# A change to a kernel

A Trainium2 kernel in raw Bass. Each change is traced through the code before it is run; then its result is given, and at the end why.

## The inputs

From the reference program:

~~~python
kernel_name = 'mk_prb_d4_jaxref_r8_e63c30'
~~~

The reference program's inputs, by name, type and shape:

~~~text
L0_attn_x: float32 [4, 1024, 128]
L0_attn_W: float32 [128, 128]
L0_attn_bias: float32 [128]
L0_ffn_W_r: float32 [128, 128]
L0_ffn_W_k: float32 [128, 128]
L0_ffn_W_v: float32 [128, 128]
L0_ffn_mu_r: float32 [128]
L0_ffn_mu_k: float32 [128]
L1_attn_qkv: float32 [128, 3, 16, 64]
L1_attn_out_w: float32 [16, 64, 128]
L1_attn_rpe_bias: float32 [16, 256]
L1_ffn_gate_w: float32 [128, 8]
L1_ffn_gate_b: float32 [8]
L1_ffn_w1: float32 [8, 128, 512]
L1_ffn_b1: float32 [8, 512]
L1_ffn_w2: float32 [8, 512, 128]
L1_ffn_b2: float32 [8, 128]
L1_ffn_ln_g: float32 [128]
L1_ffn_ln_b: float32 [128]
L2_attn_Wq: float32 [128, 128]
L2_attn_Wk: float32 [128, 128]
L2_attn_Wv: float32 [128, 128]
L2_attn_Wo: float32 [128, 128]
L2_ffn_router_w: float32 [128, 8]
L2_ffn_router_b: float32 [8]
L2_ffn_w1: float32 [8, 128, 512]
L2_ffn_b1: float32 [8, 512]
L2_ffn_w2: float32 [8, 512, 128]
L2_ffn_b2: float32 [8, 128]
L2_ffn_ow1: float32 [128, 512]
L2_ffn_ob1: float32 [512]
L2_ffn_ow2: float32 [512, 128]
L2_ffn_ob2: float32 [128]
L3_attn_conv_w: float32 [128, 1, 3]
L3_attn_maa_x: float32 [128]
L3_attn_maa_w: float32 [128]
L3_attn_maa_k: float32 [128]
L3_attn_maa_v: float32 [128]
L3_attn_maa_r: float32 [128]
L3_attn_maa_g: float32 [128]
L3_attn_maa_w1: float32 [128, 160]
L3_attn_maa_w2: float32 [5, 32, 128]
L3_attn_time_decay: float32 [128]
L3_attn_decay_w1: float32 [128, 64]
L3_attn_decay_w2: float32 [64, 128]
L3_attn_Wr: float32 [128, 128]
L3_attn_Wk: float32 [128, 128]
L3_attn_Wv: float32 [128, 128]
L3_attn_Wg: float32 [128, 128]
L3_attn_Wo: float32 [128, 128]
L3_attn_ln_w: float32 [128]
L3_attn_ln_b: float32 [128]
L3_attn_gate_w: float32 [128, 128]
L3_attn_gate_b: float32 [128]
L3_ffn_W_r: float32 [128, 128]
L3_ffn_W_k: float32 [128, 128]
L3_ffn_W_v: float32 [128, 128]
L3_ffn_mu_r: float32 [128]
L3_ffn_mu_k: float32 [128]
~~~

## The kernel

This version passes the check below. Parts that the changes do not touch are left out, as marked.

~~~python
import concourse.bass as bass
from concourse import mybir
from contextlib import ExitStack
import numpy as np
F32 = mybir.dt.float32
BF16 = mybir.dt.bfloat16
U32 = mybir.dt.uint32
I32 = mybir.dt.int32
ALU = mybir.AluOpType
ACT = mybir.ActivationFunctionType
AX = mybir.AxisListType
P = 128
B, T = 4, 1024
N = B * T
NT = N // P
TT = T // P
CH = 512
CT = CH // P
# ... lines 19 to 23 left out
    def sb(self, name, shape, dt=F32):
        return self.ctx.enter_context(self.nc.sbuf_tensor(f"{self.tag}_{name}", shape, dt))
# ... lines 26 to 35 left out
def load_columns(sp, sem, dst, src, lo=0, hi=None):
    hi = hi or src.shape[1]
    cuts = list(range(lo, hi, 2048)) + [hi]
# ... lines 39 to 41 left out
def constants(nc, G, wts, first, small, tab, late):
    ph = Phase(nc, "init")
# ... lines 44 to 46 left out
    H, S = 16, 256
# ... lines 48 to 50 left out
    t1, t2, rest, dist, zero = (WB[:, n * 1280:n * 1280 + w] for n, w in enumerate((K + T, T, T, T, T)))
    rpe, slopes = small
    tail, qtail = (late.enter_context(nc.sbuf_tensor("tab_" + n, [H, 6, T], BF16)) for n in ("tail", "qtail"))
    with nc.Block() as block:
        @block.sync
        def _(sp):
            lo, n = rpe
            sp.dma_start(G["WA"][0:H, lo:lo + n + 1], wts[0][0:H, lo:lo + n + 1]).then_inc(small_in, 16)
# ... lines 59 to 62 left out
        def _(pool):
            pool.iota(dist, [[-1, T]], base=T // 2, channel_multiplier=0, allow_small_or_imprecise_dtypes=True)
            pool.memset(zero, 0.0)
            pool.memset(t1[:, 0:K], -30000.0).then_inc(blank, 1)
            pool.memset(G["ident"][:, :], 0.0).then_inc(made, 1)
# ... lines 68 to 73 left out
            pool.affine_select(out=G["ident"][:, :], in_=G["ident"][:, :], compare_op=ALU.not_equal, fill=1.0,
                               base=0, pattern=[[-1, P]], channel_multiplier=1).then_inc(made, 1)
            pool.affine_select(out=G["tri"][:, :], in_=G["tri"][:, :], compare_op=ALU.is_ge, fill=0.0,
                               base=0, pattern=[[1, P]], channel_multiplier=-1).then_inc(made, 1)
# ... lines 78 to 106 left out
def layernorm(nc, G, tag, loads=None):
    ph = Phase(nc, tag)
    X, XNT = G["X"], G["XNT"]
    stats = ph.sb("stats", [P, NT, 6])
    mean, half, sq, m2, var, sd, rstd = (ph.sb(n, [P, NT]) for n in ("mean", "half", "sq", "m2", "var", "sd", "rstd"))
    XR = G["XR"]
# ... lines 113 to 119 left out
    with nc.Block() as block:
# ... lines 121 to 125 left out
        def _(dve):
# ... lines 127 to 130 left out
            def moments(h):
                cut = slice(h * H, (h + 1) * H)
# ... lines 133 to 142 left out
            def inverse(h):
                cut = slice(h * H, (h + 1) * H)
# ... lines 145 to 163 left out
        def _(act):
            def deviation(h):
                cut = slice(h * H, (h + 1) * H)
# ... lines 167 to 176 left out
        def _(pe):
            for c in range(NT // CT):
# ... lines 179 to 181 left out
                for k in range(CT):
                    ins = pe.transpose(pst[c % NB][:, k * P:(k + 1) * P], XR[:, c * CT + k, :], G["ident"][:, :])
                ins.then_inc(tr_done, 1)
    ph.end()
def channel_mix(nc, G, tag, wr, wk, wv, mu_r, mu_k, attn=None):
    ph = Phase(nc, tag)
    X, XNT = G["X"], G["XNT"]
# ... lines 189 to 200 left out
        ph.sem(n) for n in names)
    def tokens(c, by):
        return XNT[:, c // 2, by + c % 2 * CH:by + (c % 2 + 1) * CH]
    with nc.Block() as block:
        @block.vector
        def _(dve):
# ... lines 207 to 227 left out
            def add(c):
                dve.wait_ge(tr_done, c + 1)
                rows = X[:, c * CT:(c + 1) * CT, :]
                dve.tensor_tensor(rows, rows, pst[c % NV][:, :].rearrange("p (k d) -> p k d", k=CT), ALU.add).then_inc(x_done, 1)
# ... lines 232 to 259 left out
        def _(pe):
# ... lines 261 to 278 left out
            def turn(c):
# ... lines 280 to 283 left out
                for k in range(CT):
                    ins = pe.transpose(pst[c % NV][:, k * P:(k + 1) * P], delta[:, s, k * P:(k + 1) * P], G["ident"][:, :])
# ... lines 286 to 300 left out
def attention(nc, G, tag, wq_all, wk_all, wv_all, wo_all, tab, scale, w1, w2, trips, sp_extra, pool_extra):
    ph = Phase(nc, tag)
    X, XNT, XR = G["X"], G["XNT"], G["XR"]
    HG = 2
    D = P // HG
    first_trip, end_trip = trips
    TRIPS = end_trip - first_trip
    NG = 2 * TRIPS
    IT = NG * B
# ... lines 310 to 314 left out
    chunk_at = {key: k for k, key in enumerate(chunks)}
    turn_at = {key: k for k, key in enumerate(turns)}
# ... lines 317 to 321 left out
    PT = ph.sb("PT", [P, 4, T])
    S_low = w1.rearrange("p (n t) -> p n t", n=4)
    S_high = XR[:, :, :].rearrange("p (n k) d -> p n (k d)", n=4)
    V = [w2[:, s * T:(s + 1) * T].rearrange("p (j d) -> p j d", j=TT) for s in range(2)]
    mU = [w2[:, (2 + s) * T:(3 + s) * T] for s in range(2)]
# ... lines 327 to 330 left out
    pO = ph.ps("O")
    pP = ph.ps("P")
# ... lines 333 to 338 left out
        ph.sem(n) for n in ("tps", "tsba", "tsbd", "pvps", "osb", "yps", "xsb"))
# ... lines 340 to 361 left out
    with nc.Block() as block:
# ... lines 363 to 415 left out
        def _(pe):
# ... lines 417 to 427 left out
            def evacuated(it, job):
                if job == 0:
                    pe.wait_ge(v_sb, it * 2 + 2)
                elif job in (1, 2):
                    pe.wait_ge(q_sb, it * 2 + 2 + job)
                elif job == 3:
                    pe.wait_ge(k_sb, it * 2 + 3)
                elif job == 4:
# ... lines 436 to 447 left out
            def scores(it, b, i, c):
# ... lines 449 to 454 left out
                lo, hi = span(i0, c)
                for u in range(HG):
                    k = chunk_at[i0, c, u]
                    half = slice(u * D, (u + 1) * D)
                    pe.wait_ge(s_sb, at * R + k + 1)
                    pe.matmul(pS[k % NB][:, 0:hi - lo], Qf[half, b0 % 2, i0 * P:(i0 + 1) * P], Kf[half, b0 % 2, lo:hi],
                              start=True, stop=True).then_inc(s_ps, 1)
            def turn(it, i, u):
                pe.wait_ge(n_sb, it * U + i * HG + u + 1)
                for c in range(i // CT + 1):
                    k = turn_at[i, u, c]
                    pe.wait_ge((t_sb_a, t_sb_d)[k % 2], it * HALF + k // 2 + 1)
                    lo, hi = span(i, c)
                    for j in range(lo // P, hi // P):
                        ins = pe.transpose(pT[k % 2][:, j * P - lo:(j + 1) * P - lo], soft(i, u)[:, j * P:(j + 1) * P],
                                           G["ident"][:, :])
                    ins.then_inc(t_ps, 1)
            def values(it, s, i):
# ... lines 473 to 479 left out
                for j in range(i + 1):
                    for u in range(HG):
                        half = slice(u * D, (u + 1) * D)
                        ins = pe.matmul(pO[half, i % CT * P:(i % CT + 1) * P], V[s][:, j, half],
                                        PT[:, i % 2 * HG + u, j * P:(j + 1) * P], start=(j == 0), stop=(j == i))
# ... lines 485 to 514 left out
            for job in range(6):
                if job in (1, 2):
                    pe.wait_ge(q_sb, job)
                elif job in (3, 4):
                    pe.wait_ge(k_sb, job - 2)
                elif job == 5:
# ... lines 521 to 525 left out
            pe.wait_ge(v_sb, IT * 2 + 2)
            for j in range(2):
                output(IT, 0, j)
        @block.scalar
        def _(act):
# ... lines 531 to 537 left out
            def exponentials(it, i):
                at, _, i0 = ahead(it, 0, i)
                for u in range(HG):
                    n = i0 * HG + u
                    act.wait_ge(s_sb, NB + at * R + chunk_at[i0, i0 // CT, u] + 1)
                    act.activation(soft(i0, u), soft(i0, u), ACT.Exp, bias=nmax[:, n:n + 1], scale=-1.0,
                                   accum_out=rsum[:, n:n + 1]).then_inc(p_sb, 1)
            def copies(it, i, u):
                for c in range(i // CT + 1):
                    k = turn_at[i, u, c]
                    if k % 2 == 0:
                        lo, hi = span(i, c)
                        act.wait_ge(t_ps, it * R + k + 1)
                        act.copy(PT[:, i % 2 * HG + u, lo:hi], pT[0][:, 0:hi - lo]).then_inc(t_sb_a, 1)
            def empty(it, s, c):
                act.wait_ge(pv_ps, it * TT + CT * (c + 1))
                act.copy(mU[s][:, c * CH:(c + 1) * CH], pO[:, :]).then_inc(o_sb, 1)
# ... lines 555 to 578 left out
        def _(dve):
# ... lines 580 to 582 left out
            def bias(g2, gp, b, i, c):
# ... lines 584 to 590 left out
                L = length(i0)
                lo, hi = span(i0, c)
                first, end = L - 1 - lo, L - hi - 1
                for u in range(HG):
# ... lines 595 to 598 left out
                    start = 3.0e38
# ... lines 600 to 603 left out
                    dve.tensor_tensor_reduce(out=soft(i0, u)[:, lo:hi], in0=pS[k % NB][:, 0:hi - lo],
                                             in1=tb[:, table, u, first:(end if end >= 0 else None):-1], scale=-1.0,
                                             scalar=start, op0=ALU.add, op1=ALU.min, accum_out=peak).then_inc(s_sb, 1)
            def copies(it, i, u):
                for c in range(i // CT + 1):
                    k = turn_at[i, u, c]
                    if k % 2:
                        lo, hi = span(i, c)
                        dve.wait_ge(t_ps, it * R + k + 1)
                        dve.tensor_copy(PT[:, i % 2 * HG + u, lo:hi], pT[1][:, 0:hi - lo]).then_inc(t_sb_d, 1)
# ... lines 614 to 626 left out
                    copies(it, i, 0)
                    inverse(it, i + 1)
                    if i in OUT:
                        add(it, (b - 1) % B, OUT[i])
                    if PROJECT.get(i) in (0, 1):
                        project_q(it + 1, 1 - s, PROJECT[i])
                    copies(it, i, 1)
                    for c in range(2):
                        bias(g2, gp, b, i + LEAD, c)
            dve.sem_inc(s_sb, NB)
            dve.sem_inc(t_sb_d, 1)
            for half in range(2):
                project_q(0, 0, half)
            for i in range(LEAD):
                bias(0, 0, 0, i, 0)
            inverse(0, 0)
            loops(dve, body)
            for j in range(2):
                add(IT, B - 1, j)
    ph.end()
def alibi_attention(nc, G, V9, qstack, kstack, w1, w2, ybuf, R):
    ph = Phase(nc, "a2")
    HU = V9.shape[2]
    IT = V9.shape[1]
    HW = HU // 2
    SR = qstack.shape[1]
    MR = SR - 6
    ROW = (slice(0, SR), slice(64, 64 + SR))
    NS = 3
# ... lines 656 to 666 stand in the diff
    minus, res = w2[0:ROWS, 3 * CH:3 * CH + P], w2[0:ROWS, 3 * CH + P:3 * CH + 2 * P]
    mrow = ph.sb("mrow", [ROWS, 3, P], BF16)
    OT = w2[:, CH:3 * CH].rearrange("p (c t) -> p c t", c=2)
    rinv = ph.sb("rinv", [P, 2, CT, HU])
    SB = 3
    pS = [ph.ps(f"S{i}") for i in range(SB)]
    pE = [ph.ps(f"E{i}", (P, 2, CH)) for i in range(2)]
    pO = ph.ps("O")
    sunits = [(i, 0) for i in (3, 2, 1, 0, 4, 5, 6, 7)] + [(i, 1) for i in (7, 6, 5, 4)]
# ... lines 676 to 681 stand in the diff
    zeroed, consts, cleared = ph.sem("zeroed"), ph.sem("consts"), ph.sem("cleared")
    stack_in = [ph.sem(f"stackin{s}") for s in range(NS)]
    mrow_in = [ph.sem(f"mrowin{s}") for s in range(NS)]
    ring_in, ring_out, m_part, m_row = (ph.sem(n) for n in ("ringin", "ringout", "mpart", "mrow"))
    e_ps, e_sb, weighed, o_sb, r_inv = (ph.sem(n) for n in ("eps", "esb", "weighed", "osb", "rinvs"))
    def ahead(it, n):
        at, k = (it + 2, n - LEAD) if n >= LEAD else (it + 1, n + LEAD)
        return (at, k) if at < IT else None
    ring = {}
    def take(*use):
        ring[use] = len(ring)
    for k in range(STEPS):
        for u in range(HU):
            take("s", 0, k, u)
    for k in range(LEAD):
        for u in range(HU):
            take("s", 1, k, u)
        if k == 0:
            take("m", 0)
    for it in range(IT):
        for n in range(STEPS):
# ... lines 703 to 711 stand in the diff
    take("o", IT - 1, 1)
    with nc.Block() as block:
# ... lines 714 to 727 stand in the diff
                pool.wait_ge(m_part, it * 3 + 1)
                pool.tensor_tensor(res, minus, mrow[:, 0, :], ALU.subtract).then_inc(m_part, 1)
                pool.wait_ge(m_part, it * 3 + 2)
                pool.tensor_copy(mrow[:, 1, :], res).then_inc(m_part, 1)
                pool.wait_ge(m_part, it * 3 + 3)
                pool.tensor_tensor(mrow[:, 2, :], res, mrow[:, 1, :], ALU.subtract).then_inc(m_row, 1)
                if it == 0:
                    pool.wait_ge(R["stored"], 16 * R["stores"])
                for t in range(it * NT // IT, (it + 1) * NT // IT):
                    place = bass.IndirectOffsetOnAxis(ap=R["place"][:, t:t + 1], axis=0)
                    pool.indirect_dma_start(out=G["X"][:, t, :], out_offset=None, in_=ybuf[:, :], in_offset=place,
                                            compute_op=ALU.add).then_inc(R["gathered"], 16)
        @block.sync
        def _(sp):
            def load(it):
                s, h = it % NS, it * HU
                for half in range(2):
                    for dst, src in ((QS, qstack), (KS, kstack)):
                        sp.dma_start(dst[s][ROW[half], :, :], bass.AP(src.tensor, (h + half) * SR * T,
                                                                      [[T, SR], [2 * SR * T, HW], [1, T]]))\
                          .then_inc(stack_in[s], 16)
            def maxima(it):
                s = it % NS
                for a in range(3):
                    if a < 2:
                        sp.wait_ge(m_part, it * 3 + (1, 3)[a])
                    else:
                        sp.wait_ge(m_row, it + 1)
                    for half in range(2):
# ... lines 757 to 762 left out
            for it in range(IT - 1):
                maxima(it + 1)
                if it + NS < IT:
                    sp.wait_ge(e_ps, (it + 1) * EQ)
                    load(it + NS)
            for s in range(NS):
                uses = len(range(s, IT, NS))
                sp.wait_ge(stack_in[s], uses * LOADS)
                sp.wait_ge(mrow_in[s], uses * ROW_IN)
        @block.tensor
        def _(pe):
            def first(it, k, pair):
                i, c = sunits[k]
                s = it % NS
                if k == 0 and pair == 0:
                    pe.wait_ge(stack_in[s], (it // NS + 1) * LOADS)
                n = min((c + 1) * CH, (i + 1) * P) - c * CH
                at = ring["s", it, k, 2 * pair]
                for half in range(2):
                    pe.wait_ge(ring_out, at + half + 1)
                    ins = pe.matmul(pS[(at + half) % SB][:, 0:n], QS[s][ROW[half], pair, i * P:(i + 1) * P],
                                    KS[s][ROW[half], pair, c * CH:c * CH + n], start=True, stop=True)
                    ins.then_inc(ring_in, 1)
            def turn_maxima(it):
                at = ring["m", it]
                pe.wait_ge(ring_out, max(at, SB + ring["s", it, STEPS - 1, HU - 1]) + 1)
                pe.transpose(pS[at % SB][0:ROWS, 0:P], mx[:, it % NS, :, :, :].rearrange("p h w t -> p (h w t)"),
                             G["ident"][:, :]).then_inc(ring_in, 1)
            def second(it, q):
                c, j = eunits[q // 2]
                s = it % NS
                if q == 0:
                    pe.wait_ge(mrow_in[s], (it // NS + 1) * ROW_IN)
                pe.wait_ge(e_sb, it * EQ + q + 1)
                off = max(0, j * P - c * CH)
                diag = j >= c * CT
                for half in range(2):
# ... lines 800 to 807 stand in the diff
                if j == 0 and it + c:
                    pe.wait_ge(o_sb, 2 * it + c)
# ... lines 810 to 816 stand in the diff
                at = ring["o", it, c]
                pe.wait_ge(o_sb, 2 * it + c + 1)
                pe.wait_ge(ring_out, at + 1)
                for t in range(CT):
                    ins = pe.transpose(pS[at % SB][:, t * P:(t + 1) * P], OT[:, c, t * P:(t + 1) * P], G["ident"][:, :])
# ... lines 822 to 828 stand in the diff
            for k in range(LEAD):
                for pair in range(2):
                    first(1, k, pair)
                if k == 0:
# ... lines 833 to 855 stand in the diff
            def exponentials(it, q):
# ... lines 857 to 863 stand in the diff
                    act.wait_ge(ring_in, ring["o", it - 1, c] + 1)
                act.copy(OT[:, c, :], pO[:, :]).then_inc(o_sb, 1)
            act.sem_inc(e_sb, 2)
            act.wait_ge(cleared, 1)
# ... lines 868 to 876 stand in the diff
        @block.vector
        def _(dve):
            def maximum(it, k):
                i, c = sunits[k]
                s = it % NS
                n = min((c + 1) * CH, (i + 1) * P) - c * CH
                for u in range(HU):
                    at = ring["s", it, k, u]
                    peak = mx[:, s, u % 2, u // 2, i:i + 1]
                    before = mx2[:, s, u % 2, u // 2, i - CT:i - CT + 1]
                    dve.wait_ge(ring_in, at + 1)
                    if c < i // CT:
                        dve.tensor_reduce(before, pS[at % SB][:, 0:n], AX.X, ALU.max).then_inc(ring_out, 1)
                    else:
                        if at >= 2:
                            dve.wait_ge(ring_out, SB + at - 1)
                        dve.tensor_tensor_reduce(out=masked[:, at % 2, 0:n], in0=pS[at % SB][:, 0:n], in1=maskq[:, CH - n:CH], scale=1.0,
                                                 scalar=before if c else -3.0e38, op0=ALU.add, op1=ALU.max,
                                                 accum_out=peak).then_inc(ring_out, 1)
            def rows(it):
                at = ring["m", it]
                dve.wait_ge(ring_in, at + 1)
                if it:
                    dve.wait_ge(m_row, it)
                dve.tensor_scalar(minus, pS[at % SB][0:ROWS, 0:P], -1.0, None, ALU.mult).then_inc(ring_out, 1)
            def normalise(it, c):
                at = ring["o", it, c]
                v = pS[at % SB][:, :].rearrange("p (t u d) -> p t u d", t=CT, u=HU)
                dve.wait_ge(ring_in, at + 1)
                dve.reciprocal(rinv[:, c, :, :], v[:, :, :, 8]).then_inc(r_inv, 1)
                dve.wait_ge(r_inv, 2 * it + c + 1)
# ... lines 908 to 914 stand in the diff
                maximum(1, k)
                if k == 0:
                    rows(0)
            for it in range(IT):
# ... lines 919 to 927 stand in the diff
            normalise(IT - 1, 1)
    ph.end()
def alibi_out(nc, G, wo, R):
    ph = Phase(nc, "a2o")
    X = G["X"]
    mix = G["XR"][:, :, :].rearrange("p a b -> p (a b)").rearrange("p (i t c) -> p i t c", i=4 * B, t=TT)
    rows = ph.sb("rows", [P, 2, CT, 4, 32])
    mT = ph.sb("mT", [P, 2, CH])
    pT = [ph.ps(f"T{i}") for i in range(2)]
    pY = [ph.ps(f"Y{i}") for i in range(2)]
    r_sb, t_ps, t_sb, y_ps, y_sb = (ph.sem(n) for n in ("rsb", "tps", "tsb", "yps", "ysb"))
    chunks = NT // CT
    with nc.Block() as block:
        @block.tensor
        def _(pe):
            def turn(c):
                if c >= 2:
                    pe.wait_ge(t_sb, c - 1)
                pe.wait_ge(r_sb, c + 1)
                for j in range(CT):
                    ins = pe.transpose(pT[c % 2][:, j * P:(j + 1) * P],
                                       rows[:, c % 2, j, :, :].rearrange("p g d -> p (g d)"), G["ident"][:, :])
                ins.then_inc(t_ps, 1)
            turn(0)
            for c in range(chunks):
                if c + 1 < chunks:
                    turn(c + 1)
                pe.wait_ge(t_sb, c + 1)
                if c >= 2:
# ... lines 957 to 969 left out
        def _(dve):
            def gather(c):
# ... lines 972 to 974 left out
                dve.tensor_copy(rows[:, c % 2, :, :, :].rearrange("p t g d -> p g t d"),
# ... lines 976 to 985 left out
def moe_route(nc, G, gw, gb, R):
    ph = Phase(nc, "f1r")
    XNT, XR = G["XNT"], G["XR"]
    E, W, TL = 8, R["width"], R["tiles"]
# ... lines 990 to 1005 left out
    pL, pC, pD, pE = (ph.ps(n) for n in ("L", "C", "D", "E"))
    const, own, bias_sb, bias_ps, lg_ps, both_sb, cnt_ps, dif_sb, ex_sb = (
        ph.sem(n) for n in ("const", "own", "biassb", "biasps", "lgps", "bothsb", "cntps", "difsb", "exsb"))
    ends_sb, ends_ps, past_sb, eid_ps, rows_out = (
        ph.sem(n) for n in ("endssb", "endsps", "pastsb", "eidps", "rowsout"))
    flat = "p n e -> p (n e)"
    with nc.Block() as block:
        @block.sync
        def _(sp):
            sp.dma_start(R["rows"].rearrange("(n p) d -> p n d", p=P), XR[:, :, :]).then_inc(rows_out, 16)
# ... lines 1016 to 1021 left out
        def _(pool):
            pool.memset(zrows[:, :], 0.0).then_inc(const, 1)
            pool.iota(io[:, :, :], [[0, NT], [1, E]], base=0, channel_multiplier=0,
                      allow_small_or_imprecise_dtypes=True).then_inc(const, 1)
            pool.iota(steps[:, :, :], [[0, E], [P, NT]], base=0, channel_multiplier=0,
                      allow_small_or_imprecise_dtypes=True).then_inc(const, 1)
            pool.iota(tile_io[:, :], [[1, TL]], base=0, channel_multiplier=0,
# ... lines 1029 to 1032 left out
        def _(pe):
            pe.wait_ge(bias_sb, 1)
            pe.matmul(pE[:, 0:E], G["ones"][0:E, :], dg[:, :], start=True, stop=True).then_inc(bias_ps, 1)
# ... lines 1036 to 1044 left out
            for k in range(2):
                ins = pe.matmul(pE[0:E, k:k + 1], ends[:, k, :], part[:, :], start=True, stop=True)
# ... lines 1047 to 1050 left out
        def _(act):
            act.wait_ge(dif_sb, 1)
            act.activation(ex[:, :], dif[:, :], ACT.Exp).then_inc(ex_sb, 1)
        @block.vector
        def _(dve):
# ... lines 1056 to 1060 left out
            dve.tensor_scalar(dg[:, :], G["ident"][0:E, 0:E], gb, None, ALU.mult).then_inc(bias_sb, 1)
            dve.wait_ge(bias_ps, 1)
            chain(dve.tensor_copy(gbr[:, :], pE[:, 0:E]))
# ... lines 1064 to 1106 left out
            chain(dve.tensor_copy(ends_e[:, :], pE[0:E, 0:2]))
            dve.tensor_scalar(from_end[:, :], tile_io[:, :], ends_e[:, 0:1], None, ALU.is_ge).then_inc(past_sb, 1)
            chain(dve.tensor_scalar(from_first[:, :], tile_io[:, :], ends_e[:, 1:2], None, ALU.is_ge))
# ... lines 1110 to 1114 left out
def moe_tiles(nc, G, w12, b2, R):
    ph = Phase(nc, "f1t")
# ... lines 1117 to 1133 left out
        ph.sem(n) for n in ("wok", "bok", "xps", "xsb", "up", "gelu", "down", "sumsb", "ysb", "spreadps", "spreadsb"))
    with nc.Block() as block:
# ... lines 1136 to 1161 left out
        def _(pe):
            def turn(t):
# ... lines 1164 to 1167 left out
                pe.transpose(pX[t % 2][:, :], xs[:, t, 0:P], G["ident"][:, :]).then_inc(x_ps, 1)
# ... lines 1169 to 1185 left out
            for half in range(2):
                for e in range(4):
                    ins = pe.matmul(pU[half][:, e * P:(e + 1) * P], G["ident"][0:8, 4 * half + e:4 * half + e + 1].to_broadcast([8, P]),
# ... lines 1189 to 1236 left out
def routing(nc, G, layer):
    W, TL = P + 1, 2 * NT + 8
    def sb(name, shape, dt):
        return layer.enter_context(nc.sbuf_tensor("f1" + name, shape, dt))
# ... lines 1241 to 1243 left out
    R["rows"] = nc.dram_tensor("f1_rows", [N, P], F32).ap()
# ... lines 1245 to 1250 left out
def dispatch(R):
    ring, ring_in, sent = R["ring"], R["ring_in"], R["sent"]
    def fetch(sp):
        for k in range(2 * NT):
            if k >= 3:
                sp.wait_ge(sent[k % 3], 16 * (k // 3))
            sp.dma_start(ring[:, k % 3, 0:P], R["rows"][k % NT * P:(k % NT + 1) * P, :]).then_inc(ring_in[k % 3], 16)
# ... lines 1258 to 1280 left out
def moe_join(nc, G, rows, R):
    ph = Phase(nc, "f1j")
# ... lines 1283 to 1289 left out
        ph.sem(n) for n in ("rowsin", "st", "mv", "sd", "rs", "sh", "on", "g", "x"))
    wide = [P, CT, P]
    with nc.Block() as block:
        @block.sync
        def _(sp):
            sp.dma_start(lng[:, :], bass.AP(rows.tensor, 0, [[0, P], [1, P]])).then_inc(rows_in, 16)
            sp.dma_start(lnb[:, :], bass.AP(rows.tensor, P, [[0, P], [1, P]])).then_inc(rows_in, 16)
            sp.wait_ge(rows_in, 32)
        @block.scalar
        def _(act):
            for c in range(NT // CT):
                cols = slice(c * CT, (c + 1) * CT)
# ... lines 1302 to 1317 left out
        def _(dve):
# ... lines 1319 to 1327 left out
            for c in range(NT // CT):
                cols = slice(c * CT, (c + 1) * CT)
# ... lines 1330 to 1342 left out
def front(nc, G, rw, rb, w1, b1, w2, b2, ow1, ob1, ow2, rows, buf, ybuf, wq, wk, wv, V9, qstack, kstack, scale, R):
    ph = Phase(nc, "f2")
    X, XNT, XR = G["X"], G["XNT"], G["XR"]
    E, FC, CAP = 8, 4, 160
# ... lines 1347 to 1350 left out
    def carve(n):
        lo, used[0] = used[0], used[0] + n
        return G["WA"][:, lo:lo + n]
# ... lines 1354 to 1367 left out
        ph.sb(n, [P, NT]) for n in ("eid", "rank", "valid", "inval", "spare", "slot", "scf", "gaf", "tmp"))
    sc_i, ga_i = ph.sb("sci", [P, NT], U32), R["place"]
    NP = 4
    parts = ph.sb("parts", [P, NP, 3, T], BF16)
# ... lines 1372 to 1377 left out
        ph.sem(n) for n in ("biassb", "biasps", "lgps", "own", "onehot", "cntps", "slots"))
    o_up, o_relu, o_down, o_sum, o_add = (ph.sem(n) for n in ("oup", "orelu", "odown", "osum", "oadd"))
    v_ps, v_sb, j_ps, j_high, j_rest, j_mid, j_low = (
        ph.sem(n) for n in ("vps", "vsb", "jps", "jhigh", "jrest", "jmid", "jlow"))
    parts_out = [ph.sem(f"partsout{n}") for n in range(NP)]
    bt_ps, bt_sb, up, act_up, dve_up, down, act_down, yt_ps, yt_sb = (
        ph.sem(n) for n in ("btps", "btsb", "up", "actup", "dveup", "down", "actdown", "ytps", "ytsb"))
# ... lines 1385 to 1389 left out
    def job(j):
        return j // 4, j // 2 % 2, j % 2, j // 2 % NP
    def ready(group):
        return ((group[-1] + 1) * P - 1) // CAP + 1
    with nc.Block() as block:
        @block.sync
        def _(sp):
            sp.dma_start(ob2, bass.AP(rows.tensor, 2 * P, [[0, P], [1, P]])).then_inc(ob_in, 16)
# ... lines 1398 to 1401 left out
            for j in range(1, JOBS, 2):
                b, s, _, place = job(j)
                stack = (qstack, kstack)[s]
                for a in range(3):
                    sp.wait_ge((j_high, j_mid, j_low)[a], j + 1)
                    for n, pair in enumerate(PAIRS):
# ... lines 1408 to 1410 left out
            for n, group in enumerate(groups):
                sp.wait_ge(yt_sb, n + 1)
                lo, hi = group[0], group[-1] + 1
                sp.dma_start(ybuf[lo * P:hi * P, :].rearrange("(t p) d -> p t d", p=P), yr[:, lo:hi, :]).then_inc(R["stored"], 16)
            for place in range(NP):
                sp.wait_ge(parts_out[place], 16 * 6 * (JOBS // 2 // NP))
            sp.wait_ge(ob_in, 16)
        @block.gpsimd
        def _(pool):
            pool.memset(zrow, 0.0).then_inc(const, 1)
            pool.iota(io[:, :, :], [[0, NT], [1, E]], base=0, channel_multiplier=0,
                      allow_small_or_imprecise_dtypes=True).then_inc(const, 1)
            pool.iota(spare[:, :], [[P, NT]], base=SL, channel_multiplier=1,
                      allow_small_or_imprecise_dtypes=True).then_inc(const, 1)
            pool.memset(zero[:, :], 0.0).then_inc(const, 1)
            pool.memset(V9[:, :, :, :, 8:9].rearrange("p i u t d -> p (i u) t d"), 1.0).then_inc(const, 1)
# ... lines 1427 to 1435 left out
        def _(pe):
# ... lines 1437 to 1495 left out
            for n, group in enumerate(groups):
# ... lines 1497 to 1500 left out
                for t in group:
                    ins = pe.transpose(pS[n % 2][:, (t - group[0]) * P:(t - group[0] + 1) * P], bt[:, t, :], G["ident"][:, :])
                ins.then_inc(bt_ps, 1)
            def ups(e):
                pe.wait_ge(bt_sb, ((e + 1) * CAP - 1) // (CT * P) + 1)
                for f in range(FC):
# ... lines 1507 to 1509 left out
                    elif n % 2:
# ... lines 1511 to 1513 left out
                    pe.matmul(pU[n % 3][:, 0:CAP], w1[:, n * P:(n + 1) * P], bT[:, e * CAP:(e + 1) * CAP],
                              start=True, stop=True).then_inc(up, 1)
            def downs(e):
# ... lines 1517 to 1522 left out
                for f in range(FC):
                    n = e * FC + f
                    ins = pe.matmul(pY[e % 2][:, 0:CAP], w2[:, n * P:(n + 1) * P], he[:, e % 2, f, :],
                                    start=(f == 0), stop=(f == FC - 1))
                ins.then_inc(down, 1)
            def turn(n):
# ... lines 1529 to 1534 left out
                for t in group:
                    ins = pe.transpose(pS[n % 2][:, (t - group[0]) * P:(t - group[0] + 1) * P], yT[:, t * P:(t + 1) * P],
                                       G["ident"][:, :])
                ins.then_inc(yt_ps, 1)
            ups(0)
            for e in range(E):
# ... lines 1541 to 1543 left out
                for n, group in enumerate(groups):
                    if ready(group) == e:
                        turn(n)
            for n, group in enumerate(groups):
# ... lines 1548 to 1550 left out
        def _(act):
# ... lines 1552 to 1558 left out
            def values(n):
                b, half = divmod(n, 2)
                act.wait_ge(v_ps, n + 1)
                act.copy(V9[:, b * 4:b * 4 + 4, :, half * CT:(half + 1) * CT, 0:8].rearrange("p g u t d -> p (g u) t d"),
                         pS[n % 2][:, :].rearrange("p (t n d) -> p n t d", t=CT, d=8)).then_inc(v_sb, 1)
            def high(j):
                b, s, half, place = job(j)
                act.wait_ge(j_ps, j + 1)
                if j >= 2 * NP and half == 0:
                    act.wait_ge(parts_out[place], 16 * 6 * (j // 2 // NP))
# ... lines 1569 to 1595 left out
        def _(dve):
# ... lines 1597 to 1614 left out
            def split(j):
                b, s, half, place = job(j)
                cols = slice(half * CH, (half + 1) * CH)
# ... lines 1618 to 1627 left out
            dve.tensor_scalar(dg[:, :], G["ident"][0:E, 0:E], rb, None, ALU.mult).then_inc(bias_sb, 1)
# ... lines 1629 to 1673 left out
            for n, group in enumerate(groups):
                lo, hi = group[0] * P, (group[-1] + 1) * P
                dve.wait_ge(bt_ps, n + 1)
                dve.tensor_copy(bT[:, lo:hi], pS[n % 2][:, 0:hi - lo]).then_inc(bt_sb, 1)
            def yrows(n):
                lo, hi = groups[n][0], groups[n][-1] + 1
                dve.wait_ge(yt_ps, n + 1)
                dve.tensor_copy(yr[:, lo:hi, :].rearrange("p t d -> p (t d)"), pS[n % 2][:, 0:(hi - lo) * P]).then_inc(yt_sb, 1)
            for e in range(E):
# ... lines 1683 to 1689 left out
                for n, group in enumerate(groups):
                    if ready(group) == e - 1:
                        yrows(n)
            for n, group in enumerate(groups):
# ... lines 1694 to 1696 left out
def wkv(nc, G, tag, w, mixer, spare, out):
    ph = Phase(nc, tag)
    X, XNT = G["X"], G["XNT"]
# ... lines 1700 to 1729 left out
        ph.sem(n) for n in ("ldx", "lmixed", "lrk", "lrelu", "lk2", "lsig", "lv", "ldelta", "ltr", "lx"))
    stored = ph.sem("stored")
    rows_out = out.rearrange("(n p) d -> p n d", p=P)
    consts, ca_sb, x5_sb, dec_sb, xv_sb, rs_sb, g1_sb, g2_sb, gn_sb, yg_sb = (
        ph.sem(n) for n in ("consts", "casb", "x5sb", "decsb", "xvsb", "rssb", "g1sb", "g2sb", "gnsb", "ygsb"))
    dx1, dx2, xv1, ln_sb, de_sb, yc_sb = (ph.sem(n) for n in ("dx1", "dx2", "xv1", "lnsb", "desb", "ycsb"))
    v_ps, kv_ps, scanned, sum_sb, sr_sb, y_ps, c_ps = (
        ph.sem(n) for n in ("vps", "kvps", "scanned", "sumsb", "srsb", "yps", "cps"))
    KINDS = ("t5a", "t5b", "gate", "m_w", "m_k", "d1", "m_v", "d2", "m_r", "k", "m_g", "r", "g", "cen", "var", "out")
    emptied = {kind: ph.sem("e" + kind.replace("_", "")) for kind in KINDS}
    cuts = (slice(0, CH), slice(CH, T))
# ... lines 1741 to 1745 left out
        after = [(kind, b + 1) for kind in NEXT.get(v, ()) if b + 1 < B]
# ... lines 1747 to 1753 left out
    place = {key: n for n, key in enumerate(ring)}
# ... lines 1755 to 1760 left out
    with nc.Block() as block:
# ... lines 1762 to 1782 left out
        def _(pool):
            pool.memset(eps[:, :], GN_EPS)
            pool.memset(Sb[:, :, T:T + 1], 0.0).then_inc(consts, 1)
# ... lines 1786 to 1799 left out
        def _(pe):
            def product(kind, b, h):
# ... lines 1802 to 1806 left out
                if kind in ("t5a", "t5b", "gate"):
# ... lines 1808 to 1810 left out
                    elif kind == "t5b":
# ... lines 1812 to 1814 left out
                elif kind == "m_g":
                    pe.wait_ge(emptied["t5b"], count)
                    ins = pe.matmul(out[:, :], w["maa_w2e"], t5b[:, cut], start=True, stop=True)
                elif kind in ("m_w", "m_k", "m_v", "m_r"):
# ... lines 1819 to 1821 left out
                elif kind == "d2":
                    pe.wait_ge(emptied["d1"], count)
                    ins = pe.matmul(out[:, :], w["decay_w2"][0:64, :], td[:, cut], start=True, stop=True)
                elif kind in ("d1", "k", "r", "g"):
                    name, weights, rows = {"d1": ("w", "decay_w1", 64), "k": ("k", "Wk", P), "r": ("r", "Wr", P),
                                           "g": ("g", "Wg", P)}[kind]
                    pe.wait_ge(emptied["m_" + name], count)
                    pe.matmul(out[0:rows, :], w[weights], shifted(b, h, 1), start=True, stop=False)
                    ins = pe.matmul(out[0:rows, :], w[weights], mixed[name][:, cut], start=False, stop=True)
                elif kind == "cen":
                    pe.wait_ge(yg_sb, b + 1)
                    ins = pe.matmul(out[:, :], centre[:, :], yg[:, cut], start=True, stop=True)
                elif kind == "var":
                    pe.wait_ge(emptied["cen"], count)
                    ins = pe.matmul(out[:, :], w["mean8"], sq[:, cut], start=True, stop=True)
                else:
                    pe.wait_ge(gn_sb, b + 1)
                    for t in range(CT):
                        lo = h * CH + t * P
                        ins = pe.matmul(out[:, t * P:(t + 1) * P], yg[:, lo:lo + P], w["Wo"], start=True, stop=True)
# ... lines 1842 to 1881 left out
            def turn(c):
                s = SLOT[c]
                pe.wait_ge(l_delta, c + 1)
                for t in range(CT):
                    ins = pe.transpose(high[s][:, t * P:(t + 1) * P], mdelta[s][:, t * P:(t + 1) * P], G["ident"][:, :])
# ... lines 1887 to 1912 left out
            pe.wait_ge(consts, 3)
# ... lines 1914 to 1943 left out
        def _(act):
# ... lines 1945 to 1947 left out
            def evacuate(kind, b):
                for h in range(2):
# ... lines 1950 to 1953 left out
                    elif kind == "t5b":
                        ins = act.activation(t5b[:, cut], src[0:32, :], ACT.Tanh)
                    elif kind == "gate":
                        ins = act.activation(gate[s][:, cut], src[:, :], ACT.Sigmoid, bias=w["gate_b"])
                    elif kind == "d1":
                        ins = act.activation(td[:, cut], src[0:64, :], ACT.Tanh)
                    elif kind == "d2":
                        ins = act.activation(dec[s][:, cut], src[:, :], ACT.Exp, bias=w["time_decay"])
                    elif kind == "k":
                        ins = act.copy(k[s][:, cut], src[:, :])
                    elif kind == "r":
                        ins = act.copy(r[s][:, cut], src[:, :])
                    elif kind == "g":
                        ins = act.activation(g[s][:, cut], src[:, :], ACT.Silu)
                    elif kind == "cen":
# ... lines 1969 to 1973 left out
            def decay(b):
                act.wait_ge(emptied["d2"], 2 * b + 2)
                act.activation(dec[b % 2][:, :], dec[b % 2][:, :], ACT.Exp, scale=-1.0).then_inc(dec_sb, 1)
            def deviation(b):
                act.wait_ge(emptied["var"], 2 * b + 2)
                act.activation(rs[:, :], rs[:, :], ACT.Exp, scale=-0.5).then_inc(rs_sb, 1)
# ... lines 1980 to 1993 left out
            act.wait_ge(consts, 3)
# ... lines 1995 to 2037 left out
        def _(dve):
# ... lines 2039 to 2073 left out
            def output(b):
                for h in range(2):
                    dve.wait_ge(c_ps, place["out", b, h] + 1)
                    lo = b * TT + h * CT
                    dve.tensor_tensor(X[:, lo:lo + CT, :], X[:, lo:lo + CT, :],
                                      bank("out", b, h)[:, :].rearrange("p (k d) -> p k d", k=CT),
                                      ALU.add).then_inc(emptied["out"], 1)
            dve.tensor_tensor(centre[:, :], G["ident"][:, :], w["mean8"], ALU.subtract).then_inc(consts, 1)
            dve.tensor_scalar(less[:, :], w["conv_w"][:, 1:2], -1.0, None, ALU.add).then_inc(consts, 1)
# ... lines 2083 to 2097 left out
            def collect(c):
                rows = X[:, c * CT:(c + 1) * CT, :]
# ... lines 2100 to 2102 left out
                dve.tensor_tensor(rows, rows, high[SLOT[c]].rearrange("p (k d) -> p k d", k=CT), ALU.add).then_inc(l_x, 1)
            dve.wait_ge(consts, 3)
# ... lines 2105 to 2169 left out
def pack(inputs):
# ... lines 2171 to 2187 left out
    for m, name in enumerate("qkv"):
# ... lines 2189 to 2210 left out
    w2 = a["L3_attn_maa_w2"]
    put("Amaa_w2", np.concatenate([np.concatenate([w2[f] if g == f else np.zeros_like(w2[f]) for g in range(4)], 0)
                                   for f in range(4)], 1), 2)
    put("Amaa_w2e", w2[4], 2)
# ... lines 2215 to 2220 left out
    rows = np.stack([a["L1_ffn_ln_g"], a["L1_ffn_ln_b"], a["L2_ffn_ob2"]])
    return [np.ascontiguousarray(np.concatenate(c, 1)) for c in cols] + [np.ascontiguousarray(rows)], at
def build(nc, x, wts, rows, out, at, stages="0f1g23h"):
    with ExitStack() as ctx:
        def sb(name, shape, dt=F32):
            return ctx.enter_context(nc.sbuf_tensor(name, shape, dt))
        G = dict(X=sb("X", [P, NT, P]), XNT=sb("XNT", [P, B, TP]), XR=sb("XR", [P, NT, P]),
                 WA=sb("WA", [P, max(wts[0].shape[1], wts[2].shape[1])]), ident=sb("ident", [P, P]),
# ... lines 2229 to 2232 left out
        def w(name, rows=P):
            part, lo, n = at[name]
            return (G["WA"], G["WB"], G["WA"])[part][0:rows, lo:lo + n]
# ... lines 2236 to 2250 left out
        with ExitStack() as layer:
# ... lines 2252 to 2257 left out
            moe_join(nc, G, rows, R)
        layernorm(nc, G, "n2", lambda sp: sp.wait_ge(G["in2"], G["in2_n"]))
        if "2" in stages:
            buf = nc.dram_tensor("slots", [8 * 160 + N, P], F32).ap()
            ybuf = nc.dram_tensor("slot_out", [8 * 160 + 1, P], F32).ap()
            with nc.sbuf_tensor("V9", [P, 4 * B, 4, TT, 9], F32) as V9, nc.sbuf_tensor("f2place", [P, NT], U32) as place:
                R = dict(place=place, stores=3, stored=nc.alloc_semaphore("f2_stored"), gathered=nc.alloc_semaphore("f2_gathered"))
                front(nc, G, w("rw"), w("rb", 8), w("x1"), w("xb1"), w("x2"), w("xb2"), w("ow1"), w("ob1"), w("ow2"), rows, buf,
                      ybuf, w("L2q"), w("L2k"), w("L2v"), V9, qstack, kstack, 8 ** -0.5, R)
                alibi_attention(nc, G, V9, qstack, kstack, w("w12")[:, 0:4 * T], w("w12")[:, 4 * T:8 * T], ybuf, R)
# ... lines 2268 to 2271 left out
        if "3" in stages:
# ... lines 2273 to 2277 left out
            spare = [G["WA"][:, lo:lo + T] for lo in range(free, G["WA"].shape[1] - T + 1, T)]
            rows = G["XR"][:, :, :].rearrange("p n d -> p (n d)")
            spare += [rows[:, lo:lo + T] for lo in range(0, NT * P, T)]
            wkv(nc, G, "a3", aw, tuple(w("L3" + n) for n in ("W_r", "W_k", "W_v", "mu_r", "mu_k")), spare, out)
def kernel(**inputs):
# ... lines 2283 to 2287 left out
    arrays = {"in_x": x} | {f"in_w{i}": m for i, m in enumerate(packed)}
# ... lines 2289 to 2293 left out
~~~

## The check

Each version is built for the chip and then run in the instruction-level simulator with its race detector on. The run must end, and the outputs must be finite and agree with the reference within bounds. A version can fail by a data race, a semaphore race, a deadlock, NaN or inf, wrong values, a read of memory that it has not written, or a refusal by the build. The simulator fills memory that was never written with NaN and refuses most reads of bytes that still belong to an earlier tile. The race detector takes semaphore waits and drains, with what follows from them, as order. Queue order serves between TensorE's matmuls and transposes, except in the row-tile case below; on another engine it does not order a compute instruction's write after an earlier compute instruction's read, whatever the distance. It also counts as data races, when nothing orders them, two engines on one PSUM bank and 32-partition quadrant, reads included; two matmuls from different row tiles of one tiling mode into one bank and quadrant; and two Pool instructions in which different Q7 cores both read or both write the same 16 partitions, the cores being counted from each operand's start partition. A wait on an engine's compute instruction covers its earlier compute instructions. Most reads of SBUF or PSUM bytes last written under another tensor's name are refused, padding included.

## Change 1, to the kernel above

~~~diff
--- before.py
+++ after.py
@@ -656,11 +656,13 @@
     mix = G["XR"][:, :, :].rearrange("p a b -> p (a b)").rearrange("p (i t c) -> p i t c", i=IT, t=TT)
     QS = [ph.sb(f"QS{s}", [P, HW, T], BF16) for s in range(NS)]
     KS = [ph.sb(f"KS{s}", [P, HW, T], BF16) for s in range(NS)]
-    identb, maskk = (ph.sb(n, [P, P], BF16) for n in ("identb", "maskk"))
+    HP = P // 2
+    units, masks = (ph.sb(n, [P, 2, P], BF16) for n in ("units", "masks"))
     maskq, masked = ph.sb("maskq", [P, CH]), ph.sb("masked", [P, 2, CH])
     zeros = w2[:, 0:CH]
-    NP = 4
-    PT = w1[:, 0:NP * 2 * CH].rearrange("p (s v t) -> p s v t", s=NP, v=2)
+    NP = 6
+    PT = [(w1, w2)[s // 4][:, lo:lo + 2 * CH].rearrange("p (v t) -> p v t", v=2)
+          for s, lo in enumerate([s * 2 * CH for s in range(4)] + [4 * CH + s * 2 * CH for s in range(2)])]
     mx = ph.sb("mx", [P, NS, 2, HW, TT])
     mx2 = ph.sb("mx2", [P, NS, 2, HW, CT])
     ROWS = HU * TT
@@ -676,6 +678,7 @@
     eunits = [(c, j) for c in range(2) for j in range((c + 1) * CT)]
     STEPS = len(sunits)
     LEAD = 6
+    LAG = 2
     EQ = STEPS * 2
     LOADS = 16 * 4
     ROW_IN = 16 * 6
@@ -703,9 +706,9 @@
             if ahead(it, n):
                 for u in range(HU):
                     take("s", *ahead(it, n), u)
-            if n == 1 and it:
+            if n == LAG and it:
                 take("o", it - 1, 1)
-            if n == CT + 1:
+            if n == CT + LAG:
                 take("o", it, 0)
             if n == LEAD and it + 1 < IT:
                 take("m", it + 1)
@@ -714,14 +717,20 @@
         @block.gpsimd
         def _(pool):
             pool.memset(zeros, 0.0).then_inc(zeroed, 1)
-            pool.tensor_copy(identb[:, :], G["ident"][:, :]).then_inc(consts, 1)
             pool.memset(maskq[:, :], 0.0).then_inc(consts, 1)
-            pool.memset(maskk[:, :], 0.0).then_inc(consts, 1)
+            pool.memset(masks[:, :, :], 0.0).then_inc(consts, 1)
+            pool.memset(units[:, :, :], 0.0).then_inc(consts, 1)
+            for k in range(2):
+                for half in range(2):
+                    rows = slice(half * HP, (half + 1) * HP)
+                    pool.tensor_copy(units[rows, k, k * HP:(k + 1) * HP], G["ident"][rows, rows]).then_inc(consts, 1)
             pool.wait_ge(consts, 3)
             pool.affine_select(out=maskq[:, CH - P:CH], in_=maskq[:, CH - P:CH], compare_op=ALU.is_ge, fill=-3.0e38,
                                base=0, pattern=[[-1, P]], channel_multiplier=1).then_inc(consts, 1)
-            pool.affine_select(out=maskk[:, :], in_=maskk[:, :], compare_op=ALU.is_ge, fill=-3.0e38,
-                               base=0, pattern=[[1, P]], channel_multiplier=-1).then_inc(consts, 1)
+            for half in range(2):
+                rows = slice(half * HP, (half + 1) * HP)
+                pool.affine_select(out=masks[rows, :, :], in_=masks[rows, :, :], compare_op=ALU.is_ge, fill=-3.0e38,
+                                   base=0, pattern=[[-HP, 2], [1, P]], channel_multiplier=-1).then_inc(consts, 1)
             for it in range(IT):
                 pool.wait_ge(ring_out, SB + ring["m", it] + 1)
                 pool.tensor_copy(mrow[:, 0, :], minus).then_inc(m_part, 1)
@@ -800,8 +809,11 @@
                     ins = pe.matmul(pE[q % 2][:, half, off:CH], KS[s][ROW[half], q % 2, j * P:(j + 1) * P],
                                     QS[s][ROW[half], q % 2, c * CH + off:(c + 1) * CH], start=True, stop=not diag)
                 if diag:
-                    for half in range(2):
-                        ins = pe.matmul(pE[q % 2][:, half, off:off + P], identb[:, :], maskk[:, :], start=False, stop=True)
+                    for k in range(2):
+                        for half in range(2):
+                            rows = slice(half * HP, (half + 1) * HP)
+                            ins = pe.matmul(pE[q % 2][:, half, off:off + (k + 1) * HP], units[rows, k, :],
+                                            masks[rows, k, 0:(k + 1) * HP], start=False, stop=k == 1)
                 ins.then_inc(e_ps, 1)
             def weigh(it, n):
                 c, j = eunits[n]
@@ -810,7 +822,7 @@
                 pe.wait_ge(e_sb, it * EQ + 2 * n + 4)
                 off = max(0, j * P - c * CH)
                 for u in range(HU):
-                    ins = pe.matmul(pO[32 * u:32 * u + 9, off:CH], V9[:, it, u, j, :], PT[:, (2 * n + u // 2) % NP, u % 2, off:CH],
+                    ins = pe.matmul(pO[32 * u:32 * u + 9, off:CH], V9[:, it, u, j, :], PT[(2 * n + u // 2) % NP][:, u % 2, off:CH],
                                     start=(j == 0), stop=(j == (c + 1) * CT - 1))
                 ins.then_inc(weighed, 1)
             def turn_out(it, c):
@@ -822,7 +834,7 @@
                 ins.then_inc(ring_in, 1)
             pe.wait_ge(zeroed, 1)
             pe.matmul(pO[:, :], zeros[:, 0:P], zeros, start=True, stop=True).then_inc(cleared, 1)
-            pe.wait_ge(consts, 5)
+            pe.wait_ge(consts, 10)
             for k in range(STEPS):
                 for pair in range(2):
                     first(0, k, pair)
@@ -833,23 +845,24 @@
                     turn_maxima(0)
             for it in range(IT):
                 for n in range(STEPS):
+                    if n >= LAG:
+                        weigh(it, n - LAG)
+                    elif it:
+                        weigh(it - 1, n + STEPS - LAG)
                     second(it, 2 * n)
                     if ahead(it, n):
                         first(*ahead(it, n), 0)
                     second(it, 2 * n + 1)
-                    if n:
-                        weigh(it, n - 1)
-                    elif it:
-                        weigh(it - 1, STEPS - 1)
                     if ahead(it, n):
                         first(*ahead(it, n), 1)
-                    if n == 1 and it:
+                    if n == LAG and it:
                         turn_out(it - 1, 1)
-                    if n == CT + 1:
+                    if n == CT + LAG:
                         turn_out(it, 0)
                     if n == LEAD and it + 1 < IT:
                         turn_maxima(it + 1)
-            weigh(IT - 1, STEPS - 1)
+            for n in range(STEPS - LAG, STEPS):
+                weigh(IT - 1, n)
             turn_out(IT - 1, 1)
         @block.scalar
         def _(act):
@@ -857,7 +870,7 @@
                 c, j = eunits[q // 2]
                 off = max(0, j * P - c * CH)
                 act.wait_ge(e_ps, it * EQ + q + 1)
-                act.activation(PT[:, q % NP, :, off:CH], pE[q % 2][:, :, off:CH], ACT.Exp).then_inc(e_sb, 1)
+                act.activation(PT[q % NP][:, :, off:CH], pE[q % 2][:, :, off:CH], ACT.Exp).then_inc(e_sb, 1)
             def empty(it, c):
                 act.wait_ge(weighed, it * STEPS + (CT, STEPS)[c])
                 if it:
@@ -868,9 +881,9 @@
             for it in range(IT):
                 for n in range(STEPS):
                     exponentials(it, 2 * n)
-                    if n == 0 and it:
+                    if n == LAG - 1 and it:
                         empty(it - 1, 1)
-                    if n == CT:
+                    if n == CT + LAG - 1:
                         empty(it, 0)
                     exponentials(it, 2 * n + 1)
             empty(IT - 1, 1)
@@ -908,7 +921,7 @@
                 dve.tensor_tensor(mix[:, it, c * CT:(c + 1) * CT, :].rearrange("p t (u d) -> p t u d", u=HU), v[:, :, :, 0:8],
                                   rinv[:, c, :, :].unsqueeze(3).to_broadcast([P, CT, HU, 8]), ALU.mult).then_inc(ring_out, 1)
             dve.sem_inc(ring_out, SB)
-            dve.wait_ge(consts, 5)
+            dve.wait_ge(consts, 10)
             for k in range(STEPS):
                 maximum(0, k)
             for k in range(LEAD):
@@ -919,9 +932,9 @@
                 for n in range(STEPS):
                     if ahead(it, n):
                         maximum(*ahead(it, n))
-                    if n == 1 and it:
+                    if n == LAG and it:
                         normalise(it - 1, 1)
-                    if n == CT + 1:
+                    if n == CT + LAG:
                         normalise(it, 0)
                     if n == LEAD and it + 1 < IT:
                         rows(it + 1)
~~~

### Trace

1. Hunks, in order.
 - Buffers: `identb`, `maskk` become `units`, `masks`, each `[P, 2, P]` BF16. `NP` goes 4 to 6, and `PT` becomes a list of views over `w1` and `w2`.
 - `LAG = 2` is added.
 - Ring: the `take("o", ...)` places move to `n == LAG` and `n == CT + LAG`.
 - Pool setup: new memsets, four half-height copies into `units`, and two half-height `affine_select`s on `masks`; semaphore `consts`.
 - `second`: the diagonal mask goes from two K=128 matmuls to four K=64 ones, into the `pE` banks.
 - `weigh` and `exponentials`: new `PT` indexing.
 - PE and DVE: `wait_ge(consts, 10)`.
 - PE loop: `weigh` runs two steps late and ahead of `second`. ACT `empty` and DVE `normalise` move accordingly.

2. PT slots. With CH=512, slots 0 to 3 fill `w1[:, 0:4096]`. Slots 4 and 5 are `w2[:, 2048:3072]` and `w2[:, 3072:4096]`. The call passes `w("w12")[:, 4 * T:8 * T]`, which is 4096 columns, so slot 5 ends exactly at the edge. `zeros` is `w2[:, 0:512]`, `OT` is 512:1536, and `minus` and `res` are 1536:1792. There is no overlap.

3. Slot reuse. Does `exponentials(it, q)` overwrite a slot that `weigh` still reads? There are 4+8 = 12 eunits, so 24 q per trip, and 24 % 6 = 0. At step n the PE issues `weigh(it, n - 2)` before `second(it, 2 * n)`. The writer of q=2n replaces q=2n-6, read by `weigh(n - 3)`. ACT waits `e_ps >= it * EQ + q + 1`, whose increment comes from a later matmul on the same engine than that `weigh`. At n=0 of a later trip, q=0 replaces q=18 of the previous trip, weighed as unit 9 at n=11. A wait on an engine's compute instruction covers its earlier compute instructions, so reuse is ordered.

4. `weigh` inputs. It waits `it * EQ + 2 * n + 4`. With `act.sem_inc(e_sb, 2)`, that is exponentials through q=2n+1. For n=0, value 4 means q=0 and q=1. At PE step 2 both have had their `e_ps`, so no cycle arises. The last trip drains units 10 and 11 with `for n in range(STEPS - LAG, STEPS)`.

5. Evacuation. Could `weigh(it, 0)` at step 2 deadlock on `o_sb >= 2 * it`? That is `empty(it - 1, 1)`, issued by ACT at n=1 after exponential 2. It needs `weighed >= it * 12`, met by `weigh(it - 1, 11)`, which the PE issues at n=1 before `second(it, 2)`. Exponential 2 needs only that `second`, so the PE reaches step 2. In mid trip, `empty(it, 0)` at n=5 needs four weighs, and `weigh(it, 3)` is issued at n=5. `weigh(it, 4)` at n=6 then waits `2 * it + 1`. No cycle appears.

6. Ring order. The builder loop takes "s", then "o" of the previous trip at n=2, "o" of this trip at n=6, then "m" at n=6. The PE issues `first`, `turn_out(it - 1, 1)`, `turn_out(it, 0)`, `turn_maxima` at the same n, and the DVE runs `maximum`, `normalise`, `rows` in that order. The indices agree.

7. Row tiles and banks. `pE[i]` is `(P, 2, CH)` F32, so each `half` is a 2 KiB bank. The score matmul for `half` starts its operands at row 0 or 64 through `ROW[half]`. The mask matmul reads `units[rows, k, :]` and `masks[rows, k, ...]` with `rows` starting at 0 or 64 too, and writes the same `half`. Each bank is therefore fed from one row position only.

8. Mask arithmetic. `units[half*64+r, k, k*64+r]` is 1, so output partition k*64+r receives `masks[half*64+r, k, n]`. The select keeps -64k + n - r >= 0 if channels count from the operand's start, which is n >= key. For k=0 only columns 0:64 are written; columns beyond them need no masking for keys below 64. For k=1 all 128 columns are written. Zero times -3.0e38 is a finite zero. The values are right under that channel count; the Trainium skill does not say how it counts.

9. `consts` totals. Three memsets, four copies, one `maskq` select and two `masks` selects give 10, so the two waits for 10 are reachable.

10. Pool setup order. The lines run `pool.memset(units[:, :, :], 0.0).then_inc(consts, 1)`, then the four `pool.tensor_copy(units[rows, k, ...], G["ident"][rows, rows])`, and only then `pool.wait_ge(consts, 3)`. Is the memset ordered before the copies? No wait stands between them. The Trainium skill's GPSIMD page says consecutive Pool instructions are not a barrier between the Q7 cores: a core begins the next instruction once its own share is finished.

11. Which cores write? The memset covers 128 partitions from 0, so partitions 64 to 79 belong to core 4 and 112 to 127 to core 7. The copies with `half = 1` start at partition 64. Under the check's counting from the operand's start partition, core 0 writes 64 to 79 and core 3 writes 112 to 127. The bytes overlap too: for k=0, columns 0:64 of `units[64:128, 0, :]` are zeroed by cores 4 to 7 and written by cores 0 to 3. Nothing orders them. Core 0 could even write its identity rows before core 4 zeroes them. The `half = 0` copies use the same cores as the memset and are not affected.

12. Does a later wait close it? `wait_ge(consts, 3)` follows the copies in program order and so holds back the selects, not the copies. The memsets of `maskq` and `masks` do precede their selects through that wait, so those selects are ordered even for `half = 1`. The `wait_ge(consts, 10)` on PE and DVE orders consumers, not the two Pool writers. The before-version's `identb` copy had no memset of the same bytes, so this write pair is new.

13. Weighing. The slot rotation, evacuation, ring and banks close. Step 11 stands: two Pool writes by different Q7 cores to the same partitions of `units` with no semaphore between. It occurs in setup and on every schedule, ahead of any effect on values. The forecast is a data race reported on `units`.

Verdict before the run: it fails with a data race (chance of passing: 6 in 100).

### Result

The version failed with a data race.

~~~text
RaceCondition: Single-core race (core 0)
WRITE(a2_units) without proper synchronization with prior op WRITE(a2_units) which is Pool instruction #969, but this WRITE is only synchronized with Pool instructions through #965.
Prior Instruction I-23105 :  PL Memset out=[dt.bfloat16@a2_units_set:[[256, 128], [1, 256]]] mode=Const constant=0  update:S[a2_consts]++1
Current Instruction I-23106 :  PL TensorCopy out=[dt.bfloat16@a2_units_set:[[256, 64], [1, 64]]] in=[dt.float32@ident_set:[[128, 64], [1, 64]]]  update:S[a2_consts]++1
~~~

## Trying a fix

Step 10 found the missing wait: memset #969 and the next `tensor_copy` both write `a2_units`, with Pool synchronised only through #965. The reported copy is `half = 0`, which step 11 exempted. The `half = 1` operands also switch Q7 cores around the `maskq` select, so three waits are needed.

~~~diff
--- before.py
+++ after.py
@@ -721,11 +721,13 @@
             pool.memset(masks[:, :, :], 0.0).then_inc(consts, 1)
             pool.memset(units[:, :, :], 0.0).then_inc(consts, 1)
+            pool.wait_ge(consts, 3)
             for k in range(2):
                 for half in range(2):
                     rows = slice(half * HP, (half + 1) * HP)
                     pool.tensor_copy(units[rows, k, k * HP:(k + 1) * HP], G["ident"][rows, rows]).then_inc(consts, 1)
-            pool.wait_ge(consts, 3)
+            pool.wait_ge(consts, 7)
             pool.affine_select(out=maskq[:, CH - P:CH], in_=maskq[:, CH - P:CH], compare_op=ALU.is_ge, fill=-3.0e38,
                                base=0, pattern=[[-1, P]], channel_multiplier=1).then_inc(consts, 1)
+            pool.wait_ge(consts, 8)
             for half in range(2):
                 rows = slice(half * HP, (half + 1) * HP)
~~~

Three memsets give 3 before the copies, four copies give 7 before the `maskq` select, and that select gives 8 before the `masks` selects. No increment is added, so 10 stays reachable, and each later increment is ordered after the wait it could disturb. The remaining risk is a fault hidden so far: the channel count of the `masks` select at partition 64, or the half-height mask matmuls. Both look sound, so a pass is likely. Chance of passing: 82 in 100.

The patched version passed the check.

The pass bears out the three waits together and that 10 on `consts` stays reachable; nothing was run on a chip. It cures the race. The waits for 7 and 8 were not tested alone. "so three waits are needed" is too strong: by the check's rules, with the `maskq` select moved ahead of the copies, waits for 3 and 4 would do; that order was not run. The patch gives up overlap among Pool's setup instructions.

## Why change 1 failed

The rule that decides the case comes from the message: Pool queue order alone does not order an overlapping write after an earlier write, even where both start at partition 0. Before the change `identb` was protected by having a single writer, a full copy without a memset.

For the reported pair the same cores write, and harm on a chip is not settled. For the `half = 1` copies harm on a chip is not settled either: the GPSIMD page's measured case on trn2 is a read of partitions that a different core wrote, not a write after a write.

The trace in hindsight. The trace's forecast of a data race on `units` was right, but the pair it rested on is not the one reported. Step 10 found the deciding gap.

Step 11 is false in "The `half = 0` copies use the same cores as the memset and are not affected": I-23106 directly follows the memset, so it is the `k = 0`, `half = 0` copy, and it was refused. Step 13's "two Pool writes by different Q7 cores" does not describe that pair; by the trace's own count cores 0 to 3 do both writes on partitions 0 to 63.

Step 12 looks only at the memsets when it calls the selects "ordered even for `half = 1`". By the check's rule on cores, the full-height `maskq` select also needs a wait on each side, against the `half = 1` copies and the `half = 1` select on `masks`. No run isolated those two pairs.

The counts hold: 3 + 4 + 3 gives 10 on `consts`. The patched version keeps the select at partition 64, and its outputs agree with the reference, which in the simulator bears out step 8's count from the operand's start.

To carry over. When a Pool instruction writes bytes that an earlier Pool instruction wrote, such as a copy after a memset, look for a semaphore wait or a drain between the two, even when both start at the same partition; a wait placed after the second write orders nothing between them.
